# A change to a kernel

A Trainium2 kernel in Tile for eight cores. Each change is traced through the code before it is run; then its result is given, and at the end why.

## The inputs

From the reference program:

~~~python
kernel_name = 'mk_seq_preln_d1_jaxref_r4_85e362'
_drawn_inputs = setup_float32
def setup_float32(seed: int=0):
    np.random.seed(seed)
    _w = jnp.asarray
    def _L0_attn_setup():
        import jax, jax.numpy as jnp
        import numpy as np
        B, S, D, H = (2, 512, 256, 16)
        HD = D // H
        key = jax.random.key(0)
        ks = jax.random.split(key, 5)
        return {'x': jax.random.normal(ks[0], (B, S, D), dtype=jnp.float32), 'qkv_w': jax.random.normal(ks[1], (3 * D, D), dtype=jnp.float32) * (1.0 / np.sqrt(D)), 'qkv_b': jax.random.normal(ks[2], (3 * D,), dtype=jnp.float32) * 0.02, 'proj_w': jax.random.normal(ks[3], (D, D), dtype=jnp.float32) * (1.0 / np.sqrt(D)), 'proj_b': jax.random.normal(ks[4], (D,), dtype=jnp.float32) * 0.02}
    _L0_attn_in = _L0_attn_setup()
    def _L0_ffn_setup():
        import jax, jax.numpy as jnp
        import numpy as np
        FP8_MAX = 448.0
        key = jax.random.key(0)
        k_x, k_w, k_b = jax.random.split(key, 3)
        B, S, IN, OUT = (4, 2048, 256, 256)
        x = jax.random.normal(k_x, (B, S, IN), dtype=jnp.float32)
        w_fp32 = jax.random.normal(k_w, (OUT, IN), dtype=jnp.float32)
        weight_fp8 = w_fp32.astype(jnp.float8_e4m3fn).astype(jnp.float32)
        bias = jax.random.normal(k_b, (OUT,), dtype=jnp.float32)
        input_scale = jnp.ones((1,), dtype=jnp.float32)
        weight_scale = jnp.ones((1,), dtype=jnp.float32)
        return {'x': x, 'weight_fp8': weight_fp8, 'bias': bias, 'input_scale': input_scale, 'weight_scale': weight_scale}
    _L0_ffn_in = _L0_ffn_setup()
    _d = {'L0_attn_x': _L0_attn_in['x'], 'L0_attn_qkv_w': _L0_attn_in['qkv_w'], 'L0_attn_qkv_b': _L0_attn_in['qkv_b'], 'L0_attn_proj_w': _L0_attn_in['proj_w'], 'L0_attn_proj_b': _L0_attn_in['proj_b'], 'L0_ffn_weight_fp8': _L0_ffn_in['weight_fp8'], 'L0_ffn_bias': _L0_ffn_in['bias'], 'L0_ffn_input_scale': _L0_ffn_in['input_scale'], 'L0_ffn_weight_scale': _L0_ffn_in['weight_scale']}
    _x0 = _d['L0_attn_x']
    _d['L0_attn_x'] = jax.random.normal(jax.random.fold_in(jax.random.key(0), 1), (16, 512, 256), dtype=_x0.dtype)
    del _x0
    return _d
def setup_float32(seed=0):
    import zlib
    import numpy as np
    out = dict(_drawn_inputs(seed))
    spreads = {}
    factors = {}
    for name, (base, spread) in spreads.items():
        noise = np.random.default_rng([zlib.crc32(name.encode()), seed]).standard_normal(out[name].shape)
        drawn = base * np.exp(spread * noise) if base else spread * noise
        out[name] = jnp.asarray(drawn.astype(out[name].dtype))
    for name, factor in factors.items():
        out[name] = (out[name] * factor).astype(out[name].dtype)
    return out
def setup_inputs():
    return {k: jnp.asarray(v).astype(jnp.bfloat16) for k, v in setup_float32(0).items()}
~~~

## The kernel

This version passes the check below.

~~~python
from contextlib import ExitStack
import numpy as np
import concourse.bass as bass
from concourse import mybir
from concourse.masks import make_identity
F32 = mybir.dt.float32
I32 = mybir.dt.int32
BF16 = mybir.dt.bfloat16
ALU = mybir.AluOpType
ACTF = mybir.ActivationFunctionType
P = 128
S = 512
D = 256
H = 16
NB = 2
NT = S // P
GROUPS = [list(range(8))]
CHUNKS = [(0, 0, 2), (0, 2, 2), (1, 0, 2), (1, 2, 1), (1, 3, 1)]
WHOLE, HALVES = [(0, 128)], [(0, 64), (64, 128)]
PARTS = [WHOLE, WHOLE, HALVES, WHOLE, HALVES]
LO, HI, FINITE = 1e-37, 1e30, 1e37
def input_shard_spec():
    return {"L0_attn_x": (("core_a", "core_b", "hbm"), None, None)}
def kernel(tc, ins, outs):
    nc = tc.nc
    eng = mybir.EngineType
    with ExitStack() as es:
        const = es.enter_context(tc.sbuf_pool(name="const", bufs=1))
        every = [const.tile([P, 8, nq * D], BF16, name=f"every{c}") for c, (_, _, nq) in enumerate(CHUNKS)]
        heard = const.tile([2, 8, 4], BF16, name="heard")
        pools = {"work": 2, "small": 4, "ptp": 8}
        pools = [es.enter_context(tc.sbuf_pool(name=n, bufs=k)) for n, k in pools.items()]
        pools += [es.enter_context(tc.psum_pool(name=n, bufs=k)) for n, k in (("psS", 3), ("psO", 1), ("psM", 1))]
        def collective():
            return tc.collective(
                replica_groups=GROUPS, shared_outs=[e[:] for e in [*every, heard]], sems=sum(len(p) for p in PARTS) + 1
            )
        with collective() as cc:
            with tc.manual_schedule(engines={eng.PE, eng.Activation, eng.DVE, eng.Pool}):
                verdict, again = body(tc, nc, const, pools, ins, outs[0], every, heard, cc)
        safe = nc.values_load(verdict(), min_val=0, max_val=1)
        with tc.If(safe < 1):
            with collective() as cc:
                again(cc)
def body(tc, nc, const, pools, ins, out, every, heard, cc):
    work, small, ptp, psS, psO, psM = pools
    x_d = ins["L0_attn_x"]
    bt = const.tile([6, P], BF16, name="bt")
    zeros = const.tile([P, S], BF16, name="zeros")
    nc.gpsimd.memset(zeros[:, 0:2], 0.0)
    nc.vector.memset(zeros[:], 0.0)
    x_sb = [const.tile([P, NT, D], BF16, name=f"x{b}") for b in range(NB)]
    wqkv = const.tile([P, 6, D], BF16, name="wqkv")
    wp = const.tile([P, 2, D], BF16, name="wp")
    wf = const.tile([P, 2, D], BF16, name="wf")
    w_d = ins["L0_attn_qkv_w"].rearrange("(c p) d -> p c d", p=P)
    xr = [x_d[b].rearrange("(p t) d -> p t d", p=P) for b in range(NB)]
    qb = ins["L0_attn_qkv_b"]
    nc.sync.dma_start(out=x_sb[0][:, 0:2, :], in_=xr[0][:, 0:2, :])
    nc.scalar.dma_start(out=wqkv[:, 0:4:2, :], in_=w_d[:, 0:4:2, :])
    nc.sync.dma_start(out=wqkv[:, 1:4:2, :], in_=w_d[:, 1:4:2, :])
    nc.sync.dma_start(out=x_sb[0][:, 2:4, :], in_=xr[0][:, 2:4, :])
    nc.sync.dma_start(out=wqkv[:, 4:6, :], in_=w_d[:, 4:6, :])
    nc.sync.dma_start(out=bt[:], in_=qb.rearrange("(k p) -> k p", p=P))
    nc.sync.dma_start(out=wp[:], in_=ins["L0_attn_proj_w"].rearrange("(c p) d -> p c d", p=P))
    nc.sync.dma_start(out=wf[:], in_=ins["L0_ffn_weight_fp8"].rearrange("(c p) d -> p c d", p=P))
    pb_row = const.tile([1, 2, D], BF16, name="pb_row")
    nc.sync.dma_start(out=pb_row[:, 0, :], in_=ins["L0_attn_proj_b"].rearrange("(o d) -> o d", o=1))
    nc.sync.dma_start(out=pb_row[:, 1, :], in_=ins["L0_ffn_bias"].rearrange("(o d) -> o d", o=1))
    sc_in = const.tile([P, 2], BF16, name="sc_in")
    for i, n in enumerate(("L0_ffn_input_scale", "L0_ffn_weight_scale")):
        nc.sync.dma_start(out=sc_in[:, i : i + 1], in_=ins[n].rearrange("(o d) -> o d", o=1).to_broadcast([P, 1]))
    nc.sync.dma_start(out=x_sb[1][:], in_=xr[1])
    ident = const.tile([P, P], BF16, name="ident")
    make_identity(nc, ident[:])
    mask = const.tile([P, 2], F32, name="mask")
    iota = const.tile([P, 1], I32, name="iota")
    nc.gpsimd.iota(iota[:], pattern=[[0, 1]], base=0, channel_multiplier=1)
    nhalf = const.tile([P, 8], F32, name="nhalf")
    nc.gpsimd.memset(nhalf[:], -0.5)
    ones = const.tile([P, P], BF16, name="ones")
    nc.gpsimd.memset(ones[:], 1.0)
    vaug = [const.tile([P, NT, H, 32], BF16, name=f"vaug{b}") for b in range(NB)]
    wqkT = const.tile([P, 2, 2, D], BF16, name="wqkT")
    wvT = const.tile([P, 2, D], BF16, name="wvT")
    wpT = const.tile([P, 2, D], BF16, name="wpT")
    wfT = const.tile([P, 2, D], BF16, name="wfT")
    qT = [const.tile([P, 4, S], BF16, name=f"qT{b}") for b in range(NB)]
    kT = [const.tile([P, 2, S], BF16, name=f"kT{b}") for b in range(NB)]
    xn = [const.tile([P, NT, D], BF16, name=f"xn{b}") for b in range(NB)]
    xnT = [const.tile([P, 2, S], BF16, name=f"xnT{b}") for b in range(NB)]
    xb = [const.tile([P, NT, D], F32, name=f"xb{b}") for b in range(NB)]
    A = [const.tile([P, NT, D], BF16, name=f"A{b}") for b in range(NB)]
    R = const.tile([P, NB, NT, 4, 4], F32, name="R")
    MV = const.tile([P, NB, NT, 2], F32, name="MV")
    bqk = const.tile([P, 6], F32, name="bqk")
    bqm = const.tile([P, 2, 2], F32, name="bqm")
    bv = const.tile([P, 2], BF16, name="bv")
    bias_bc = const.tile([P, 2, D], F32, name="bias_bc")
    cs = const.tile([P, 1], F32, name="cs")
    cs_abs = const.tile([P, 1], F32, name="cs_abs")
    is2 = const.tile([P, 2], F32, name="is2")
    def ps(pool, tag, shape, dt=F32):
        return pool.tile(shape, dt, name=tag, tag=tag)
    def norm_stats(srcs, mv):
        sts = [small.tile([P, 6], F32, name="st") for _ in srcs]
        for st, s in zip(sts, srcs):
            nc.vector.bn_stats(out=st[:], in_=s)
        for i, st in enumerate(sts):
            nc.vector.bn_aggr(out=mv[:, i, :], in_=st[:])
    def rstd(mv, rs, n):
        nc.gpsimd.tensor_scalar(out=rs, in0=mv[:, :, 1], scalar1=1.0, scalar2=1e-5, op0=ALU.mult, op1=ALU.add)
        nc.gpsimd.tensor_tensor(out=rs, in0=rs, in1=nhalf[:, :n], op=ALU.pow)
    mv0 = [const.tile([P, 2, 2], F32, name=f"mv0_{i}") for i in range(4)]
    rs0 = [const.tile([P, 2], F32, name=f"rs0_{i}") for i in range(4)]
    def ln_stats(b, hf):
        i = 2 * b + hf
        norm_stats([x_sb[b][:, 2 * hf + u, :] for u in range(2)], mv0[i])
        rstd(mv0[i], rs0[i][:], 2)
    def ln_norm(b, hf):
        i = 2 * b + hf
        for u in range(2):
            nc.vector.tensor_scalar(
                out=xn[b][:, 2 * hf + u, :], in0=x_sb[b][:, 2 * hf + u, :], scalar1=mv0[i][:, u, 0:1],
                scalar2=rs0[i][:, u : u + 1], op0=ALU.subtract, op1=ALU.mult,
            )
    def ln_norm_pool(b, hf):
        i = 2 * b + hf
        nm = const.tile([P, 2], F32, name=f"nm{i}")
        nc.gpsimd.tensor_tensor(out=nm[:], in0=mv0[i][:, :, 0], in1=rs0[i][:], op=ALU.mult)
        nc.gpsimd.tensor_scalar(out=nm[:], in0=nm[:], scalar1=-1.0, scalar2=0.0, op0=ALU.mult, op1=ALU.add)
        for u in range(2):
            nc.gpsimd.tensor_scalar(
                out=xn[b][:, 2 * hf + u, :], in0=x_sb[b][:, 2 * hf + u, :], scalar1=rs0[i][:, u : u + 1],
                scalar2=nm[:, u : u + 1], op0=ALU.mult, op1=ALU.add,
            )
    def ln_T(b, ts, pool, tag):
        pt = ps(pool, tag, [P, 2, len(ts) * P], BF16)
        for u, t in enumerate(ts):
            for k in range(2):
                nc.tensor.transpose(pt[:, k, u * P : (u + 1) * P], xn[b][:, t, k * P : (k + 1) * P], ident[:])
        nc.vector.tensor_copy(xnT[b][:, :, ts[0] * P : (ts[-1] + 1) * P], pt[:])
    def proj_mm(dst, b, w, G, c0, n):
        for k in range(2):
            nc.tensor.matmul(
                dst, lhsT=wqkT[:, k, w, G * P : (G + 1) * P], rhs=xnT[b][:, k, c0 : c0 + n], start=(k == 0),
                stop=(k == 1), skip_group_check=True,
            )
    def q_evac(pq, b, G, par, c0, n):
        nc.vector.tensor_scalar(
            out=qT[b][:, 2 * G + par, c0 : c0 + n], in0=pq, scalar1=mask[:, par : par + 1],
            scalar2=bqm[:, G, par : par + 1], op0=ALU.mult, op1=ALU.add,
        )
    def kproj(b, G, c0, n):
        pk = ps(psM, "m", [P, n])
        proj_mm(pk[:], b, 1, G, c0, n)
        nc.vector.tensor_scalar_add(kT[b][:, G, c0 : c0 + n], pk[:], bqk[:, 2 + G : 3 + G])
    def qproj(b, G, hf):
        pq = ps(psM, "m", [P, D])
        proj_mm(pq[:], b, 0, G, hf * D, D)
        for par in range(2):
            q_evac(pq[:], b, G, par, hf * D, D)
    def vproj(b, hf):
        vproj_evac(b, hf, vproj_mm(b, hf, psM, "m"))
    def vproj_mm(b, hf, pool, tag):
        pv = ps(pool, tag, [P, 2, D])
        for u in range(2):
            for k in range(2):
                t = 2 * hf + u
                nc.tensor.matmul(
                    pv[:, u, :], lhsT=xnT[b][:, k, t * P : (t + 1) * P], rhs=wvT[:, k, :], start=(k == 0),
                    stop=(k == 1), skip_group_check=True,
                )
        return pv
    def vproj_evac(b, hf, pv):
        nc.vector.tensor_copy(
            vaug[b][:, 2 * hf : 2 * hf + 2, :, 0:16], pv[:].rearrange("p t (h i) -> p t h i", i=16)
        )
    def w_T(pt, w, cs_):
        for k in range(2):
            for i, c in enumerate(cs_):
                nc.tensor.transpose(pt[:, k, i, :], w[:, c, k * P : (k + 1) * P], ident[:])
    def wpf_T():
        pt = ps(psM, "m", [P, 2, 2, 2, P], BF16)
        w_T(pt[:, 0], wp, (0, 1))
        w_T(pt[:, 1], wf, (0, 1))
        for i, wT in enumerate((wpT, wfT)):
            nc.vector.tensor_copy(wT[:].rearrange("p k e -> p (k e)"), pt[:, i].rearrange("p k c e -> p (k c e)"))
    rows = const.tile([1, 2, D], BF16, name="rows")
    rhi = const.tile([1, D], F32, name="rhi")
    def bias_rows():
        pv = ps(psM, "m", [1, D])
        for k in range(2):
            nc.tensor.matmul(pv[:], lhsT=bv[:, k : k + 1], rhs=wpT[:, k, :], start=(k == 0), stop=(k == 1))
        nc.vector.tensor_add(rhi[:], pv[:], pb_row[:, 0, :])
        nc.vector.tensor_copy(rows[:, 0, :], rhi[:])
        nc.vector.tensor_sub(rows[:, 1, :], rhi[:], rows[:, 0, :])
        sin32 = const.tile([P, 1], F32, name="sin32")
        nc.vector.tensor_copy(sin32[:], sc_in[:, 0:1])
        nc.vector.tensor_mul(cs[:], sc_in[:, 0:1], sc_in[:, 1:2])
        isneg = const.tile([P, 1], F32, name="isneg")
        nc.vector.tensor_scalar(out=isneg[:], in0=sin32[:], scalar1=0.0, scalar2=-2.0, op0=ALU.is_lt, op1=ALU.mult)
        nc.vector.tensor_scalar_add(isneg[:], isneg[:], 1.0)
        nc.vector.tensor_mul(cs_abs[:], cs[:], isneg[:])
        nc.vector.tensor_mul(is2[:, 0:1], sin32[:], sin32[:])
        nc.vector.tensor_scalar_mul(is2[:, 1:2], is2[:, 0:1], 1e-5)
    def bias_all():
        pb = ps(psM, "m", [P, 2, D])
        for i, (lo, hi) in enumerate(((rows[:, 0, :], rows[:, 1, :]), (pb_row[:, 1, :], None))):
            nc.tensor.matmul(pb[:, i, :], lhsT=ones[0:1, :], rhs=lo, start=True, stop=hi is None, skip_group_check=True)
            if hi is not None:
                nc.tensor.matmul(pb[:, i, :], lhsT=ones[0:1, :], rhs=hi, start=False, stop=True, skip_group_check=True)
        nc.vector.tensor_copy(bias_bc[:], pb[:])
        add_bias(0)
    def add_bias(b):
        nc.gpsimd.tensor_tensor(
            out=xb[b][:], in0=x_sb[b][:], in1=bias_bc[:, 0:1, :].to_broadcast([P, NT, D]), op=ALU.add
        )
    rounds = []
    for c, (b, q0, nq) in enumerate(CHUNKS):
        kn = 4 // nq
        for g in range(4):
            for k0 in range(0, NT, kn):
                rounds.append((c, b, q0, nq, g, list(range(k0, k0 + kn))))
    NR = len(rounds)
    s_tiles, p_tiles = {}, {}
    o_tile = [None]
    def scores(r):
        c, b, q0, nq, g, kts = rounds[r]
        ts = [ps(psS, "s", [P, 2, len(kts), nq * P]) for _ in range(2)]
        s_tiles[r] = ts
        for ki, kt in enumerate(kts):
            for j in range(4):
                nc.tensor.matmul(
                    ts[j // 2][:, j % 2, ki, :], lhsT=kT[b][32 * j : 32 * j + 32, g // 2, kt * P : (kt + 1) * P],
                    rhs=qT[b][32 * j : 32 * j + 32, g, q0 * P : (q0 + nq) * P], start=True, stop=True,
                    skip_group_check=True,
                )
    def exps(r):
        p_tiles[r] = []
        for t in s_tiles.pop(r):
            pT = ptp.tile(list(t.shape), BF16, name="pT", tag="pT")
            nc.scalar.activation(pT[:], t[:], ACTF.Exp, scale=0.25)
            p_tiles[r].append(pT)
    def pv(r, warm_cols=0):
        c, b, q0, nq, g, kts = rounds[r]
        ng = 2 if nq == 1 else 1
        if kts[0] == 0 and g % ng == 0:
            o = ps(psO, "o", [P, nq, ng, 4, 32])
            o_tile[0] = o
            nc.tensor.matmul(
                o[:].rearrange("p a g b c -> p (a g b c)"), lhsT=zeros[:, 0:P], rhs=zeros[:, 0 : nq * ng * P],
                start=True, stop=False, skip_group_check=True,
            )
        o = o_tile[0]
        for _ in range(0, warm_cols, 2 * P):
            nc.tensor.matmul(
                o[:].rearrange("p a g b c -> p (a g b c)")[:, 0 : 2 * P], lhsT=zeros[:, 0:P], rhs=zeros[:, 0 : 2 * P],
                start=False, stop=False, skip_group_check=True,
            )
        pts = p_tiles.pop(r)
        for j in range(4):
            for ki, kt in enumerate(kts):
                for q in range(nq):
                    nc.tensor.matmul(
                        o[:, q, g % ng, j, :], lhsT=pts[j // 2][:, j % 2, ki, q * P : (q + 1) * P],
                        rhs=vaug[b][:, kt, 8 * (g // 2) + 2 * j + g % 2, :], start=False, stop=(kt == NT - 1),
                        skip_group_check=True,
                    )
        if kts[-1] != NT - 1 or g % ng != ng - 1:
            return
        if ng == 1:
            rr = R[:, b, q0 : q0 + nq, g, :]
            nc.vector.reciprocal(rr, o[:, :, 0, :, 16])
            nc.vector.tensor_tensor(
                out=A[b][:, q0 : q0 + nq, P * (g // 2) : P * (g // 2) + P].rearrange(
                    "p t (j s i) -> p t j s i", s=2, i=16
                )[:, :, :, g % 2, :],
                in0=o[:, :, 0, :, 0:16], in1=rr.unsqueeze(3).to_broadcast([P, nq, 4, 16]), op=ALU.mult,
            )
        else:
            G = g // 2
            rr = R[:, b, q0, 2 * G : 2 * G + 2, :]
            nc.vector.reciprocal(rr, o[:, 0, :, :, 16])
            nc.vector.tensor_tensor(
                out=A[b][:, q0, P * G : P * G + P].rearrange("p (j s i) -> p s j i", s=2, i=16),
                in0=o[:, 0, :, :, 0:16], in1=rr.unsqueeze(3).to_broadcast([P, 2, 4, 16]), op=ALU.mult,
            )
    def send(cc, c, res):
        b, q0, nq = CHUNKS[c]
        dst = out.rearrange("(r b) (p t) d -> b p r t d", b=NB, p=P)[b][:, :, q0 : q0 + nq, :]
        dst = dst.rearrange("p r t d -> p r (t d)")
        first = sum(len(p) for p in PARTS[:c])
        for i, (p0, p1) in enumerate(PARTS[c]):
            sem = cc.sems[first + i]
            inc = cc.remote_dma_broadcast_einops(
                every[c][p0:p1], res[p0:p1], remote_sem=sem, repeat="R p f -> S p R f"
            )
            cc.wait_inc(sem, inc, acquire=[every[c][p0:p1]])
        for p0, p1 in PARTS[c]:
            nc.sync.dma_start(out=dst[p0:p1], in_=every[c][p0:p1, :, 0 : nq * D])
    results = [const.tile([P, nq * D], BF16, name=f"res{c}") for c, (_, _, nq) in enumerate(CHUNKS)]
    flags = const.tile([P, 4], BF16, name="flags")
    nc.gpsimd.memset(flags[:], 1.0)
    def in_range(e, b):
        r = R[:, b].rearrange("p t g j -> p (t g j)")
        lo, hi = (const.tile([P, 64], F32, name=f"{n}{b}") for n in ("lo", "hi"))
        e.tensor_scalar(out=lo[:], in0=r, scalar1=LO, scalar2=1.0, op0=ALU.is_ge, op1=ALU.mult)
        e.tensor_scalar(out=hi[:], in0=r, scalar1=HI, scalar2=1.0, op0=ALU.is_le, op1=ALU.mult)
        e.tensor_tensor(out=lo[:], in0=lo[:], in1=hi[:], op=ALU.mult)
        return lambda: nc.vector.tensor_reduce(
            out=flags[:, b : b + 1], in_=lo[:], axis=mybir.AxisListType.X, op=ALU.min
        )
    def finite(b, n, flag):
        ok = const.tile([P, n], F32, name=f"ok{b}")
        nc.gpsimd.tensor_scalar(
            out=ok[:], in0=MV[:, b, 0:n, 1], scalar1=FINITE, scalar2=1.0, op0=ALU.is_le, op1=ALU.mult
        )
        for t in range(1, n):
            nc.gpsimd.tensor_tensor(out=ok[:, 0:1], in0=ok[:, 0:1], in1=ok[:, t : t + 1], op=ALU.mult)
        nc.gpsimd.tensor_copy(flag, ok[:, 0:1])
    def tell():
        sums = ps(psM, "m", [2, 4])
        nc.tensor.matmul(sums[:], lhsT=ones[:, 0:2], rhs=flags[:], start=True, stop=True)
        told = const.tile([2, 4], BF16, name="told")
        nc.scalar.copy(told[:], sums[:])
        inc = cc.remote_dma_broadcast_einops(heard[:], told[:], remote_sem=cc.sems[-1], repeat="R p f -> S p R f")
        cc.wait_inc(cc.sems[-1], inc, acquire=[heard[:]])
    def verdict():
        least = const.tile([1, 1], F32, name="least")
        nc.vector.tensor_reduce(out=least[:], in_=heard[0:1], axis=mybir.AxisListType.XY, op=ALU.min)
        safe = const.tile([1, 1], I32, name="safe")
        nc.vector.tensor_scalar(out=safe[:], in0=least[:], scalar1=P - 0.5, scalar2=None, op0=ALU.is_ge)
        return safe[:]
    def again(cc):
        for b in range(NB):
            with tc.For_i(0, NT, 1) as t:
                qt = work.tile([P, 4, P], BF16, name="qt")
                at = work.tile([P, D], BF16, name="at")
                nc.vector.tensor_copy(qt[:], qT[b][:, :, bass.ds(t * P, P)])
                for h in range(H):
                    G, i, par = h // 8, h % 8 // 2, h % 2
                    sc = ps(psS, "s", [P, S])
                    rows32 = slice(32 * i, 32 * i + 32)
                    nc.tensor.matmul(
                        sc[:], lhsT=qt[rows32, 2 * G + par, :], rhs=kT[b][rows32, G, :],
                        start=True, stop=True,
                    )
                    top = small.tile([P, 1], F32, name="top")
                    nc.vector.tensor_reduce(out=top[:], in_=sc[:], axis=mybir.AxisListType.X, op=ALU.max)
                    nc.vector.tensor_scalar_mul(top[:], top[:], -0.25)
                    pr = ptp.tile([P, S], BF16, name="pT", tag="pT")
                    nc.scalar.activation(pr[:], sc[:], ACTF.Exp, bias=top[:], scale=0.25)
                    pt = ps(psM, "m", [P, NT, P], BF16)
                    for k in range(NT):
                        nc.tensor.transpose(pt[:, k, :], pr[:, k * P : (k + 1) * P], ident[:])
                    pT = ptp.tile([P, NT, P], BF16, name="pT", tag="pT")
                    nc.vector.tensor_copy(pT[:], pt[:])
                    o = ps(psO, "o", [P, 32])
                    for k in range(NT):
                        nc.tensor.matmul(
                            o[:], lhsT=pT[:, k, :], rhs=vaug[b][:, k, h, :], start=(k == 0), stop=(k == NT - 1)
                        )
                    rr = small.tile([P, 1], F32, name="rr")
                    nc.vector.reciprocal(rr[:], o[:, 16:17])
                    nc.vector.tensor_scalar_mul(at[:, 16 * h : 16 * h + 16], o[:, 0:16], rr[:])
                nc.vector.tensor_copy(A[b][:, bass.ds(t, 1), :], at[:].unsqueeze(1))
        for c in range(len(CHUNKS)):
            for step, _ in post(c, cc, main=False):
                step()
    def post(c, cc=cc, main=True):
        b, q0, nq = CHUNKS[c]
        n = nq * P
        aT = work.tile([P, 2, n], BF16, name=f"aT{nq}")
        x1 = work.tile([P, nq, D], F32, name=f"x1{nq}")
        x1b = work.tile([P, nq, D], F32, name=f"x1b{nq}")
        y = work.tile([P, nq, D], F32, name=f"y{nq}")
        cc_ = work.tile([P, nq, D], F32, name=f"c{nq}")
        xq = work.tile([P, nq, D], BF16, name=f"xq{nq}")
        xqT = work.tile([P, 2, n], BF16, name=f"xqT{nq}")
        res = results[c]
        def transposes(src, t0):
            pt = ps(psM, "m", [P, 2, n], BF16)
            for u in range(nq):
                for k in range(2):
                    nc.tensor.transpose(pt[:, k, u * P : (u + 1) * P], src[:, t0 + u, k * P : (k + 1) * P], ident[:])
            return pt
        def linear(lT, wT):
            pp = ps(psM, "m", [P, nq, D])
            for u in range(nq):
                for k in range(2):
                    nc.tensor.matmul(
                        pp[:, u, :], lhsT=lT[:, k, u * P : (u + 1) * P], rhs=wT[:, k, :], start=(k == 0),
                        stop=(k == 1), skip_group_check=True,
                    )
            return pp
        def s1():
            pt = transposes(A[b], q0)
            nc.vector.tensor_copy(aT[:], pt[:])
        mv = MV[:, b, q0 : q0 + nq, :]
        rs = small.tile([P, nq], F32, name=f"rs{nq}")
        def s2():
            pp = linear(aT, wpT)
            nc.vector.tensor_add(x1[:], pp[:], xb[b][:, q0 : q0 + nq, :])
        def s2b():
            norm_stats([x1[:, u, :] for u in range(nq)], mv)
            nc.gpsimd.tensor_scalar(
                out=rs[:], in0=mv[:, :, 1], scalar1=is2[:, 0:1], scalar2=is2[:, 1:2], op0=ALU.mult, op1=ALU.add
            )
            nc.gpsimd.tensor_tensor(out=rs[:], in0=rs[:], in1=nhalf[:, :nq], op=ALU.pow)
        def s3():
            for u in range(nq):
                nc.vector.tensor_scalar(
                    out=y[:, u, :], in0=x1[:, u, :], scalar1=mv[:, u, 0:1], scalar2=rs[:, u : u + 1],
                    op0=ALU.subtract, op1=ALU.mult,
                )
        def s3b():
            nc.vector.tensor_scalar(
                out=cc_[:].bitcast(I32), in0=y[:].bitcast(I32), scalar1=0x7F800000, scalar2=0x00400000,
                op0=ALU.bitwise_and, op1=ALU.bitwise_or,
            )
            nc.vector.tensor_scalar(
                out=cc_[:], in0=cc_[:], scalar1=1.5 * 2.0**-6, scalar2=2.0**20, op0=ALU.max, op1=ALU.mult
            )
        def s4():
            for u in range(nq):
                e = nc.gpsimd if u == 1 else nc.vector
                e.tensor_tensor(out=y[:, u, :], in0=y[:, u, :], in1=cc_[:, u, :], op=ALU.add)
                e.tensor_tensor(out=xq[:, u, :], in0=y[:, u, :], in1=cc_[:, u, :], op=ALU.subtract)
        def s4b():
            nc.gpsimd.tensor_tensor(
                out=x1b[:], in0=x1[:], in1=bias_bc[:, 1:2, :].to_broadcast([P, nq, D]), op=ALU.add
            )
        def s5():
            pt = transposes(xq, 0)
            nc.vector.tensor_scalar(out=xqT[:], in0=pt[:], scalar1=448.0, scalar2=-448.0, op0=ALU.min, op1=ALU.max)
        def s6_idle():
            pp = linear(xqT, wfT)
            scaled = const.tile([P, D], F32, name="scaled")
            nc.scalar.activation(scaled[:], pp[:, 0, :], ACTF.Copy, scale=cs_abs[:])
            nc.gpsimd.tensor_tensor(out=res[:], in0=scaled[:], in1=x1b[:, 0, :], op=ALU.add)
            send(cc, c, res)
        def s6():
            if nq == 1 and main:
                return s6_idle()
            pp = linear(xqT, wfT)
            nc.vector.scalar_tensor_tensor(
                out=res[:, 0 : nq * D].rearrange("p (t d) -> p t d", t=nq), in0=pp[:], scalar=cs_abs[:], in1=x1b[:],
                op0=ALU.mult, op1=ALU.add,
            )
            send(cc, c, res)
        return [(s1, 2 * n), (s2, 4 * n), (s2b, 0), (s3, 0), (s3b, 0), (s4, 0), (s4b, 0), (s5, 2 * n), (s6, 4 * n)]
    def post_last(c, hook):
        b, q0, nq = CHUNKS[c]
        aT = work.tile([P, 2, P], BF16, name="aTl")
        x1 = const.tile([P, D], F32, name="x1l")
        x1b = const.tile([P, D], F32, name="x1bl")
        y = const.tile([P, D], F32, name="yl")
        c1 = const.tile([P, D], F32, name="cl")
        xq = const.tile([P, D], BF16, name="xql")
        xqT = const.tile([P, 2, P], BF16, name="xqTl")
        res = results[c]
        mv = MV[:, b, q0 : q0 + 1, :]
        sd = small.tile([P, 1], F32, name="sdl")
        pp = ps(psS, "s", [P, D])
        def residual():
            nc.tensor.matmul(pp[:], lhsT=ident[:], rhs=x_sb[b][:, q0, :], start=True, stop=False, skip_group_check=True)
            for i in range(2):
                nc.tensor.matmul(
                    pp[:], lhsT=ones[0:1, :], rhs=rows[:, i, :], start=False, stop=False, skip_group_check=True
                )
        def half_T(k):
            pt = ps(psS, "s", [P, P], BF16)
            nc.tensor.transpose(pt[:], A[b][:, q0, k * P : (k + 1) * P], ident[:])
            if k == 0:
                nc.vector.tensor_copy(aT[:, k, :], pt[:])
            else:
                nc.scalar.copy(aT[:, k, :], pt[:])
        def half_mm(k):
            nc.tensor.matmul(
                pp[:], lhsT=aT[:, k, :], rhs=wpT[:, k, :], start=False, stop=(k == 1), skip_group_check=True
            )
        def rest():
            norm_stats([pp[:]], mv)
            nc.scalar.copy(x1[:], pp[:])
            nc.scalar.activation(sd[:], mv[:, 0, 1:2], ACTF.Sqrt, bias=is2[:, 1:2], scale=is2[:, 0:1])
            finite(b, 4, flags[:, 3:4])
            nc.gpsimd.tensor_tensor(out=x1b[:], in0=x1[:], in1=bias_bc[:, 1, :], op=ALU.add)
            hook()
            nc.vector.reciprocal(sd[:], sd[:])
            hs = [slice(0, P), slice(P, D)]
            for h in hs:
                nc.vector.tensor_scalar(
                    out=y[:, h], in0=x1[:, h], scalar1=mv[:, 0, 0:1], scalar2=sd[:], op0=ALU.subtract, op1=ALU.mult
                )
            for h in hs:
                nc.vector.tensor_scalar(
                    out=c1[:, h].bitcast(I32), in0=y[:, h].bitcast(I32), scalar1=0x7F800000, scalar2=0x00400000,
                    op0=ALU.bitwise_and, op1=ALU.bitwise_or,
                )
            for h in hs:
                nc.vector.tensor_scalar(
                    out=c1[:, h], in0=c1[:, h], scalar1=1.5 * 2.0**-6, scalar2=2.0**20, op0=ALU.max, op1=ALU.mult
                )
            for h in hs:
                nc.vector.tensor_add(y[:, h], y[:, h], c1[:, h])
            for h in hs:
                nc.vector.tensor_sub(xq[:, h], y[:, h], c1[:, h])
            for k, h in enumerate(hs):
                pt = ps(psS, "s", [P, P], BF16) if k == 0 else ps(psM, "m", [P, P], BF16)
                nc.tensor.transpose(pt[:], xq[:, h], ident[:])
                nc.vector.tensor_scalar(
                    out=xqT[:, k, :], in0=pt[:], scalar1=448.0, scalar2=-448.0, op0=ALU.min, op1=ALU.max
                )
            tell()
            pf = ps(psS, "s", [P, D])
            for k in range(2):
                nc.tensor.matmul(
                    pf[:], lhsT=xqT[:, k, :], rhs=wfT[:, k, :], start=(k == 0), stop=(k == 1), skip_group_check=True
                )
            nc.vector.scalar_tensor_tensor(
                out=res[:, 0:D], in0=pf[:], scalar=cs_abs[:], in1=x1b[:], op0=ALU.mult, op1=ALU.add
            )
            send(cc, c, res)
        return residual, half_T, half_mm, rest
    def warm(n):
        w = ps(psO, "o", [P, S])
        for _ in range(n):
            nc.tensor.matmul(w[:], lhsT=zeros[:, 0:P], rhs=zeros[:], start=True, stop=True, skip_group_check=True)
    nc.vector.tensor_scalar(
        out=iota[:], in0=iota[:], scalar1=4, scalar2=1, op0=ALU.logical_shift_right, op1=ALU.bitwise_and
    )
    nc.vector.tensor_copy(mask[:, 1:2], iota[:])
    nc.vector.tensor_scalar(out=mask[:, 0:1], in0=mask[:, 1:2], scalar1=-1.0, scalar2=1.0, op0=ALU.mult, op1=ALU.add)
    warm(3)
    for G in range(2):
        pt = ps(psS, "s", [P, 2, 2, P], BF16)
        w_T(pt, wqkv, (G, 2 + G))
        nc.scalar.copy(wqkT[:, :, :, G * P : (G + 1) * P], pt[:])
    ln_stats(0, 0)
    ln_stats(0, 1)
    for b in range(NB):
        nc.gpsimd.memset(vaug[b][:], 1.0)
    ln_norm(0, 0)
    pt = ps(psS, "s", [P, 2, 2, P], BF16)
    warm(1)
    w_T(pt, wqkv, (4, 5))
    warm(1)
    nc.scalar.copy(wvT[:].rearrange("p k e -> p (k e)"), pt[:].rearrange("p k c e -> p (k c e)"))
    pbt = ps(psO, "o", [P, 6], BF16)
    nc.tensor.transpose(pbt[:], bt[:], ident[0:6, 0:6])
    nc.scalar.copy(bqk[:], pbt[:])
    nc.scalar.copy(bv[:], pbt[:, 4:6])
    for par in range(2):
        nc.scalar.activation(bqm[:, :, par], pbt[:, 0:2], ACTF.Copy, scale=mask[:, par : par + 1])
    ln_T(0, (0, 1), psM, "m")
    ln_norm(0, 1)
    pk = ps(psS, "s", [P, S])
    pq = ps(psS, "s", [P, S])
    proj_mm(pk[:, 0:D], 0, 1, 0, 0, D)
    proj_mm(pq[:, 0:D], 0, 0, 0, 0, D)
    nc.scalar.activation(kT[0][:, 0, 0:D], pk[:, 0:D], ACTF.Identity, bias=bqk[:, 2:3])
    q_evac(pq[:, 0:D], 0, 0, 0, 0, D)
    ln_T(0, (2, 3), psM, "m")
    q_evac(pq[:, 0:D], 0, 0, 1, 0, D)
    pv01 = vproj_mm(0, 0, psO, "o")
    vproj_evac(0, 0, pv01)
    scores(0)
    def f(fn, *args):
        return lambda: fn(*args)
    F = {r: [] for r in range(NR + 1)}
    T = {r: [] for r in range(NR + 1)}
    def add(lst, r, cols, fn, *args):
        lst[r].append((f(fn, *args), cols))
    def place(c, spots):
        for (lst, r), item in zip(spots, post(c)):
            lst[r].append(item)
    pre = {0: [f(kproj, 0, 0, D, D)]}
    add(F, 0, 1024, kproj, 0, 1, 0, S)
    add(T, 0, 512, warm, 1)
    add(F, 1, 1024, vproj, 0, 1)
    add(F, 2, 512, qproj, 0, 1, 0)
    add(F, 3, 512, qproj, 0, 0, 1)
    add(F, 4, 512, qproj, 0, 1, 1)
    add(F, 5, 1024, wpf_T)
    add(F, 6, 512, bias_rows)
    add(F, 7, 768, bias_all)
    add(T, 3, 0, ln_stats, 1, 0)
    add(T, 4, 0, ln_norm_pool, 1, 0)
    add(T, 5, 0, ln_stats, 1, 1)
    add(T, 6, 0, ln_norm_pool, 1, 1)
    add(T, 8, 1024, ln_T, 1, (0, 1, 2, 3), psM, "m")
    place(0, [(F, 9), (F, 10), (T, 10), (T, 12), (T, 13), (T, 14), (T, 14), (F, 16), (F, 17)])
    add(F, 11, 1024, kproj, 1, 0, 0, S)
    add(F, 12, 512, qproj, 1, 0, 0)
    add(F, 13, 1024, vproj, 1, 0)
    add(F, 14, 1024, vproj, 1, 1)
    add(F, 15, 1024, kproj, 1, 1, 0, S)
    place(1, [(T, 16), (T, 18), (T, 18), (T, 20), (T, 20), (T, 21), (T, 21), (T, 22), (T, 23)])
    add(T, 17, 0, add_bias, 1)
    add(F, 18, 512, qproj, 1, 1, 0)
    add(F, 20, 512, qproj, 1, 0, 1)
    add(F, 23, 512, qproj, 1, 1, 1)
    place(2, [(T, 24), (F, 25), (T, 25), (T, 26), (T, 26), (F, 28), (T, 26), (F, 29), (F, 30)])
    place(3, [(T, 28), (F, 29), (T, 29), (T, 30), (T, 30), (T, 32), (T, 30), (F, 32), (F, 32)])
    def between():
        F[NR][0][0]()
        last_flag[0]()
        F[NR][1][0]()
    last_flag = []
    def start_last():
        F[NR + 1] = post_last(len(CHUNKS) - 1, between)
        F[NR + 1][0]()
    add(T, 22, 0, lambda: in_range(nc.vector, 0)())
    add(T, 22, 0, finite, 0, 4, flags[:, 2:3])
    add(T, 31, 0, start_last)
    add(T, 31, 0, lambda: F[NR + 1][1](0))
    for r in range(NR):
        exps(r)
        for fn in pre.get(r, []):
            fn()
        warm_cols = 1024 - sum(n for _, n in F[r] + T[r]) if 3 <= r < 29 else 0
        if r >= 28:
            pv(r - 1, warm_cols)
        if r + 1 < NR:
            scores(r + 1)
        for fn, _ in F[r]:
            fn()
        if 0 < r < 28:
            pv(r - 1, warm_cols)
        for fn, _ in T[r]:
            fn()
    residual, half_T, half_mm, rest = F[NR + 1]
    root = const.tile([P, 1], F32, name="root")
    nc.scalar.activation(root[:], is2[:, 0:1], ACTF.Sqrt)
    pv(NR - 1)
    half_mm(0)
    last_flag.append(in_range(nc.gpsimd, 1))
    half_T(1)
    T[NR][0][0]()
    half_mm(1)
    rest()
    return verdict, again
~~~

## The check

Each version is built for the chip and then run in the instruction-level simulator with its race detector on. The run must end, and the outputs must be finite and agree with the reference within bounds. A version can fail by a data race, a semaphore race, a deadlock, NaN or inf, wrong values, a read of memory that it has not written, or a refusal by the build. The simulator fills memory that was never written with NaN and refuses most reads of bytes that still belong to an earlier tile. Tile gives a tile its slot at its first write; tiles of one tag take their slots in the order in which the code first writes them, while other ready work may be reordered; a deadlock over slots is found when the kernel is built.

## Change 1, to the kernel above

~~~diff
--- before.py
+++ after.py
@@ -596,9 +596,9 @@
     add(F, 13, 1024, vproj, 1, 0)
     add(F, 14, 1024, vproj, 1, 1)
     add(F, 15, 1024, kproj, 1, 1, 0, S)
-    place(1, [(T, 16), (T, 18), (T, 18), (T, 20), (T, 20), (T, 21), (T, 21), (T, 22), (T, 23)])
+    place(1, [(T, 16), (F, 18), (T, 18), (T, 20), (T, 20), (T, 21), (T, 21), (T, 22), (T, 23)])
     add(T, 17, 0, add_bias, 1)
-    add(F, 18, 512, qproj, 1, 1, 0)
+    add(F, 19, 512, qproj, 1, 1, 0)
     add(F, 20, 512, qproj, 1, 0, 1)
     add(F, 23, 512, qproj, 1, 1, 1)
     place(2, [(T, 24), (F, 25), (T, 25), (T, 26), (T, 26), (F, 28), (T, 26), (F, 29), (F, 30)])
~~~

### Trace

1. The diff, in order.
 - Hunk line 1: in `place(1, ...)` the second spot goes from `(T, 18)` to `(F, 18)`. That item is `s2` of chunk 1. It takes one `psM` tile of tag `m`, [128, 2, 256] F32, and touches `aT`, `wpT`, `xb[0][:, 2:4]` and `x1`.
 - Hunk line 2: `qproj(1, 1, 0)` goes from `F[18]` to `F[19]`. It takes one `m` tile, [128, 256] F32, and reads `wqkT` and `xnT[1][:, :, 0:256]`. It writes `qT[1][:, 2, 0:256]` and `qT[1][:, 3, 0:256]`.
 - Both changes also alter `warm_cols` for rounds 18 and 19.

2. The round numbers. `kn = 4 // nq` gives 2 for chunks 0 to 2 and 4 for chunks 3 and 4. Chunk 0 has rounds 0 to 7, chunk 1 has 8 to 15, chunk 2 has 16 to 23, chunk 3 has 24 to 27 and chunk 4 has 28 to 31. In chunk 2, rounds 16 and 17 have g=0, 18 and 19 have g=1, 20 and 21 have g=2, and 22 and 23 have g=3.

3. The order within a round below 28 is `exps(r)`, `pre`, `scores(r + 1)`, the `F[r]` list, `pv(r - 1, warm_cols)`, then the `T[r]` list. PE, Activation, DVE and Pool sit under `tc.manual_schedule`, so the traced order is the order on those engines.

4. Does `s2` at `F[18]` still follow its producers? `s1` is at `(T, 16)` and writes `aT` through `nc.vector.tensor_copy(aT[:], pt[:])`, two rounds earlier. `wpT` comes from `wpf_T` at `F[5]`. `xb[0]` comes from `add_bias(0)` inside `bias_all` at `F[7]`. `s2b` stays at `(T, 18)`, after `F[18]`, so `x1` is written before `bn_stats` reads it. The move of `s2` by itself holds.

5. Does the single `m` slot of `psM` stay in a usable order? In round 18 the only `m` tile is now the one of `s2`, consumed by its own `tensor_add`. In round 19 the only one is that of `qproj`, consumed by its two `q_evac` calls. Each tile is filled and read inside one function, so no `m` tile waits for a later one. No slot cycle arises.

6. `warm_cols`. Round 18 had 1024 - (512 + 1024) = -512, an empty `range`; now it has 1024 - 1024 = 0, also empty. Round 19 had 1024, four warm matmuls; now it has 512, two. These add zeros with `start=False` into the `o` tile of `pv(18)`. That tile was opened in `pv(18)` itself, because round 18 has `kts[0] == 0`. Values are unchanged.

7. Who reads what `qproj(1, 1, 0)` writes, and when? `q_evac` writes `qT[b][:, 2 * G + par, c0 : c0 + n]`; with G=1 and hf=0 that is indices 2 and 3, columns 0 to 255. The reader is `rhs=qT[b][32 * j : 32 * j + 32, g, q0 * P : (q0 + nq) * P]`. For rounds 20 and 21 that is `qT[1][.., 2, 0:256]`; for rounds 22 and 23 it is index 3.

8. Trips by hand around the move.
 - Round 18 issues `scores(19)` with g=1, which reads index 1, written by `qproj(1, 0, 0)` at `F[12]`. That is sound.
 - Round 19 runs `exps(19)`, then `scores(20)` with g=2, which reads `qT[1][.., 2, 0:256]`. Only after that does `F[19]` run `qproj(1, 1, 0)`.
 - Round 20 issues `scores(21)`, after the write.
 
 Before the change the write was at `F[18]`, ahead of `scores(20)`.

9. Does anything else fill those bytes first? `qT` is a `const` tile of its own with no memset. The other traced writers for b=1 are `qproj(1, 0, 0)` (indices 0 and 1, columns 0:256), `qproj(1, 0, 1)` at `F[20]` and `qproj(1, 1, 1)` at `F[23]` (columns 256:512). None covers index 2, columns 0:256. Tile can only record the late write as a write after a read; it cannot move the producer ahead of `scores(20)`. All eight matmuls of `scores(20)` therefore stream never-written bytes, which the simulator holds as NaN, on every schedule.

10. Could the fallback hide it? `again` recomputes attention from a `qT` that is complete by then, but it runs only after `scores(20)` and `exps(20)` have used the unwritten operand. The fault stands on the way.

11. Weighing: the move of `s2`, the slot and the warm counts are sound. The shift of `qproj(1, 1, 0)` by one round puts its write just after its first reader. The forecast is a read of memory that was never written, first met at `scores(20)`; NaN in the scores would be the consequence.

Verdict before the run: it reads memory that it has not written, or goes out of bounds (chance of passing: 3 in 100).

### Result

The version read memory that it had not written, or went out of bounds.

~~~text
concourse.bass_interp.WorkerFailure: Worker process crashed during simulation: 1 (exit code 1), 2 (exit code 1), 3 (exit code 1), 4 (exit code 1), 5 (exit code 1), 6 (exit code 1), 7 (exit code 1), 8 (exit code 1)
Worker 1 raised RuntimeError: Attempt to read data for sbuf tensor qT1_169 (id: 33) accessed memory that's uninitialized
(The other workers' errors are in this exception's `raised`, and on stderr.)
~~~

## Trying a fix

Steps 8 and 9 already found this fault. The message's `qT1_169` is `qT[1]`: `scores(20)`, issued in round 19, reads index 2, columns 0:256, before `qproj(1, 1, 0)` at `F[19]` writes them. The repair must put that write ahead of `scores(20)`; `F[18]` is the place the kernel used.

~~~diff
--- before.py
+++ after.py
@@ -599,5 +599,5 @@
     place(1, [(T, 16), (F, 18), (T, 18), (T, 20), (T, 20), (T, 21), (T, 21), (T, 22), (T, 23)])
     add(T, 17, 0, add_bias, 1)
-    add(F, 19, 512, qproj, 1, 1, 0)
+    add(F, 18, 512, qproj, 1, 1, 0)
     add(F, 20, 512, qproj, 1, 0, 1)
     add(F, 23, 512, qproj, 1, 1, 1)
~~~

With `qproj(1, 1, 0)` back at `F[18]`, its write comes before `scores(20)`, and the move of `s2` to `F[18]` stays. In that list `s2` runs first, because `place(1, ...)` appends first; each of the two fills and drains its own `m` tile, so the one slot passes on in order. `x1` is still written before `s2b`. `warm_cols` is again -512 in round 18 and 1024 in round 19, as in the passing kernel. Little risk remains. Chance of passing: 96 in 100.

The patched version passed the check.

The run confirms that the write at `F[18]`, ahead of `scores(20)`, clears the fault; the patched version was not run on a chip. The patch cures it and keeps `s2` at `F[18]`, but gives up the move of `qproj(1, 1, 0)` to round 19. A `pre` entry for round 19 would keep that move, since `pre` is traced before `scores(r + 1)`; no run tested it.

## Why change 1 failed

The rule that decides is the traced order in the code: Tile records a write traced after its reader only as a write after a read, so that producer cannot come ahead of it, and the simulator refuses a matmul's read of unwritten bytes. Before the change the `F` list of an earlier round protected the read.

A chip would be harmed too (not run): round 20, the first key half of g=2, would be scored from whatever those SBUF bytes held.

The trace in hindsight. The forecast was right. Steps 7 to 9 decided it: the reader's index, the order inside round 19, and the absence of another writer.

The last line of step 1 is wrong in one point: moving `s2` from `T[18]` to `F[18]` leaves the sum over `F[18] + T[18]` as it was, so only the move of `qproj(1, 1, 0)` alters `warm_cols`. The counts of step 6 hold. In the patched version they are again -512 and 1024, with no warm matmul in round 18 and four in round 19, and `s2` is still ahead of `s2b`, as step 4 requires.

To carry over. When a projection is moved between rounds of this loop, check that it is traced before the first `scores(r + 1)` that reads its columns. An entry in an `F` or `T` list needs a round lower than r, since `scores(r + 1)` is traced before `F[r]` and `T[r]`; an entry in `pre` may also stand at r itself.
